# A change to a kernel

A Trainium2 kernel in raw Bass. Each change is traced through the code before it is run; then its result is given, and at the end why.

## The inputs

The reference program's inputs, by name, type and shape:

~~~text
x: float32 [2500, 512]
src: int32 [40000]
dst: int32 [40000]
edge_type_10: int32 [40000]
edge_weight: float32 [40000]
L0_gnn_Wq: float32 [2, 512, 512]
L0_gnn_bq: float32 [2, 512]
L0_gnn_Wk: float32 [2, 512, 512]
L0_gnn_bk: float32 [2, 512]
L0_gnn_Wv: float32 [2, 512, 512]
L0_gnn_bv: float32 [2, 512]
L0_gnn_Ws: float32 [2, 512, 512]
L0_gnn_bs: float32 [2, 512]
L0_gnn_W1: float32 [512, 1024]
L0_gnn_b1: float32 [1024]
L0_gnn_W2: float32 [1024, 512]
L0_gnn_b2: float32 [512]
L0_gnn_ln_g: float32 [512]
L0_gnn_ln_b: float32 [512]
~~~

## The kernel

This version passes the check below. Parts that the changes do not touch are left out, as marked.

~~~python
import concourse.bass as bass
from concourse import mybir
from contextlib import ExitStack
F32 = mybir.dt.float32
F32R = mybir.dt.float32r
U8 = mybir.dt.uint8
BF16 = mybir.dt.bfloat16
I32 = mybir.dt.int32
ALU = mybir.AluOpType
ACT = mybir.ActivationFunctionType
AX = mybir.AxisListType
P = 128
NODES, EDGES, C, HEADS, LAYERS = 2500, 40000, 512, 8, 2
HID = 2 * C
D = C // HEADS
# ... lines 16 to 23 left out
FINE = FINE_ROWS + BLOCKS - 1
# ... lines 25 to 29 left out
CHUNKS = P // HEADS
CT = -(-FINE // CHUNKS)
SCORED = CT * CHUNKS
SLOTS = CT * P
# ... lines 34 to 41 left out
RING, V_RING = HALF, BODY
# ... lines 43 to 57 left out
BIG = 1e30
# ... lines 59 to 69 left out
    def sb(self, name, shape, dt=F32):
        return self.stack.enter_context(self.nc.sbuf_tensor(f"{self.tag}_{name}", shape, dt))
    def ps(self, name, shape):
        return self.stack.enter_context(self.nc.psum_tensor(f"{self.tag}_{name}", shape, F32))
    def sem(self, name):
        self.sems.append(self.nc.alloc_semaphore(f"{self.tag}_{name}"))
        return self.sems[-1]
# ... lines 77 to 81 left out
    def link(ins):
        count[0] += 1
        ins.then_inc(sem, 1)
        eng.wait_ge(sem, count[0])
# ... lines 86 to 92 left out
        ph = Phase(nc, stack, "const")
# ... lines 94 to 118 left out
def first_keys(nc, k):
    with ExitStack() as stack:
        ph = Phase(nc, stack, "keys0")
# ... lines 122 to 140 left out
        first, size, begins, ends_at = (ph.sb(n, [P, BLOCKS]) for n in ("first", "size", "begins", "ends_at"))
# ... lines 142 to 145 left out
        before, sizes_before = ph.sb("before", [P, BLOCKS, BLOCKS]), ph.sb("sizes_before", [P, 2, BLOCKS, BLOCKS])
# ... lines 147 to 176 left out
        QUART = 512 // P
        QUARTS = -(-CT // QUART)
        xt_ps = [ph.ps(f"xt_ps{i}", [P, C]) for i in range(2)]
        out_ps = [ph.ps(f"out_ps{i}", [P, C]) for i in range(2)]
        big = ph.ps("big", [P, 3 * 512])
# ... lines 182 to 188 left out
        turned, hi_ready, lo_ready, product, out_done = (ph.sem(n) for n in ("turned", "hi_ready", "lo_ready", "product", "out_done"))
# ... lines 190 to 214 left out
        with nc.Block() as block:
# ... lines 216 to 261 left out
            def _(pool):
                pool.wait_ge(w_hi, 1)
                nc.gpsimd.tensor_tensor(k.wq[1][:], raw[:, 1], k.wq[0][:].bitcast(F32), ALU.subtract).then_inc(w_lo, 1)
# ... lines 265 to 287 left out
            def _(pe):
                def turn(b):
# ... lines 290 to 295 left out
                    last.then_inc(turned, 1)
                def turn_tables():
# ... lines 298 to 301 left out
                    for which, table in enumerate((fine_src, key)):
                        for g in range(FINE_GROUPS):
                            last = nc.tensor.transpose(fine_pair(which, g), table[:, g, :], k.ident[:])
                    last.then_inc(tables_turned, 1)
                def turn_steps():
                    pe.wait_ge(edges_cast, 2)
                    pe.wait_ge(own_known, 1)
                    pe.wait_ge(keys_copied, QUARTS)
                    for i in range(2):
                        for g in range(FINE_GROUPS):
                            n, m = P // TPS, MIXED_GROUP
                            nc.tensor.matmul(rows_ps[:, i, g * n:(g + 1) * n], of_entry[0][:, g, i:i + 1],
                                             k.ident[:, 0:P:TPS], start=True, stop=True)
                            nc.tensor.matmul(mixed_ps[:, i, g * m:(g + 1) * m], of_entry[0][:, g, i:i + 1],
                                             k.ident[:, 1:P:TPS * BODY], start=True, stop=True)
                    for which, table in enumerate((src_f, local)):
                        for g in range(FINE_GROUPS):
                            last = nc.tensor.transpose(pair(which, g), table[:, g, :], k.ident[:])
                    last.then_inc(steps_turned, 1)
                def turn_keys(n):
# ... lines 322 to 326 left out
                    for g in range(n * QUART, min((n + 1) * QUART, CT)):
                        last = nc.tensor.transpose(key_ps[:, n % 2, (g % QUART) * P:(g % QUART + 1) * P],
                                                   key8_all[:, g * P:(g + 1) * P], k.ident[:])
                    last.then_inc(keys_turned, 1)
                def turn_ends():
                    pe.wait_ge(keys_copied, QUARTS)
                    nc.tensor.matmul(key_ps[0:1, 0, 0:P], key_s[:, 0:1], k.ident[:], start=True, stop=True)
                    nc.tensor.matmul(key_ps[0:1, 0, P:2 * P], key_s[:, SLOTS - 1:SLOTS], k.ident[:],
# ... lines 335 to 365 left out
            def _(act):
                def load_x(b):
                    act.dma_start(x[:, b % XS, :], k.x[b * P:(b + 1) * P, :]).then_inc(x_in[b % XS], 16)
                def high_part(b):
                    act.wait_ge(turned, b + 1)
# ... lines 371 to 377 left out
                def copy_keys(n):
                    at = slice(n * QUART * P, min((n + 1) * QUART, CT) * P)
# ... lines 380 to 387 left out
                def spread_keys():
                    act.wait_ge(tables_taken, 1)
                    nc.scalar.copy(key8, by_chunk.unsqueeze(3).to_broadcast([P, CT, CHUNKS, HEADS])).then_inc(keys_ready, 1)
# ... lines 391 to 404 left out
                for i in range(len(bias_rows)):
                    at = slice(32 * i, 32 * i + 1)
# ... lines 407 to 426 left out
            def _(dve):
                v = nc.vector
                link = chain(dve, steps)
                numbers = k.iota_row[:, 0:BLOCKS]
                def low_part(b):
                    dve.wait_ge(hi_ready, b + 1)
                    v.tensor_tensor(flat_xt(b, 1), xt_ps[b % 2][:], flat_xt(b, 0).bitcast(F32), ALU.subtract).then_inc(lo_ready, 1)
# ... lines 434 to 441 left out
                def low_rows():
                    dve.wait_ge(rows_hi, 1)
                    for i in range(len(bias_rows)):
                        at = slice(32 * i, 32 * i + 1)
                        last = v.tensor_tensor(rows_lo[at, :], rows_raw[at, :], k.bias[at, :].bitcast(F32), ALU.subtract)
                    last.then_inc(rows_split, 1)
                def count_below(first, stop):
                    for b in range(first, stop):
                        last = v.tensor_scalar(below[:, b, :], dst_f[:], float(b * P), 0.0, ALU.is_lt, ALU.add,
# ... lines 451 to 453 left out
                def sizes():
# ... lines 455 to 458 left out
                    link(v.tensor_scalar(stop[:], start[:, 1:], float((1 << SHIFT) - 1), None, ALU.add))
                    link(v.tensor_scalar(rows_i[:], start_i[:, 0:BLOCKS], SHIFT, None, ALU.logical_shift_right))
                    link(v.tensor_copy(first[:], rows_i[:]))
# ... lines 462 to 464 left out
                    link(v.tensor_tensor(size[:], stop[:], first[:], ALU.subtract))
                    link(v.tensor_tensor(size[:], size[:], passed[:], ALU.mult))
                square = lambda a, axis: a.unsqueeze(axis).to_broadcast([P, BLOCKS, BLOCKS])
                def ranks():
                    v.tensor_copy(rows_i[:], size[:])
                    link(v.scalar_tensor_tensor(rank[:], size[:], float(P), numbers, ALU.mult, ALU.subtract))
                    link(v.tensor_tensor(before[:], square(rank[:], 1), square(rank[:], 2), ALU.is_gt))
                    v.tensor_reduce(place[:], before[:], AX.X, ALU.add)
                def begins_of_blocks():
                    link(v.tensor_tensor(sizes_before[:, 0], before[:], square(size[:], 1), ALU.mult))
                    link(v.tensor_reduce(begins[:], sizes_before[:, 0], AX.X, ALU.add))
                    link(v.tensor_tensor(ends_at[:], begins[:], size[:], ALU.add))
                def active_blocks(u, at, first_at, stop_at):
# ... lines 478 to 481 left out
                    link(v.tensor_tensor(active[u][:], active[u][:], begun[u][:], ALU.mult))
                def pick(u, at):
                    n = WHAT[u]
                    for g in range(FINE_GROUPS):
                        last = v.tensor_tensor(picked[u][:, g], active[u][:, g].unsqueeze(1).to_broadcast([P, n, OWNERS[u]]),
                                               of_block[u][:], ALU.mult)
# ... lines 488 to 491 left out
                    link(v.tensor_scalar(row_no[u][:], row_no[u][:], float(FINE_ROWS - 1), 0.0, ALU.min, ALU.max))
                    v.tensor_copy(row_i[u][:], row_no[u][:]).then_inc(rows_known, 1)
                    v.tensor_scalar(block_lo[u][:], of_entry[u][:, :, n - 1], float(BLOCKS * P), None, ALU.add).then_inc(lo_known, 1)
                def tiles_of_places():
                    for g in range(FINE_GROUPS):
                        last = v.tensor_scalar(number[:, g:g + 1], k.iota_col[:], float(g * P), None, ALU.add)
                    v.tensor_copy(of_block[1][:, 0, :], place[:])
                    v.tensor_tensor(of_block[1][:, 1, :], first[:], begins[:], ALU.subtract)
                    link(v.tensor_scalar(of_block[1][:, 2, :], numbers, float(P), float(-BLOCKS * P), ALU.mult, ALU.add))
                    active_blocks(1, number[:], begins[:], ends_at[:])
                    pick(1, number[:])
                def lone_tiles():
                    link(v.tensor_scalar(rows_i[:], rows_i[:], 1, None, ALU.logical_shift_right))
                    link(v.tensor_copy(share[:, 1], rows_i[:]))
                    link(v.tensor_scalar(share[:, 1], share[:, 1], float(TPS), None, ALU.mult))
                    v.tensor_tensor(before[:], square(rank[:], 1), square(rank[:], 2), ALU.is_lt)
                    v.tensor_copy(share_first[:, 1], first[:])
                    link(v.tensor_tensor(share[:, 0], size[:], share[:, 1], ALU.subtract))
                    v.tensor_tensor(share_first[:, 0], first[:], share[:, 1], ALU.add)
                    for u in range(2):
                        last = v.tensor_tensor(sizes_before[:, u], before[:], square(share[:, u], 1), ALU.mult)
# ... lines 513 to 515 left out
                    v.tensor_scalar(share_begins[:, 1], share_begins[:, 1], float(LONE), None, ALU.add)
                    link(v.tensor_reduce(pairs[:], share[:, 0], AX.X, ALU.add))
                    link(v.tensor_scalar(pairs[:], pairs[:], float(TPS - 1), None, ALU.add))
# ... lines 519 to 522 left out
                def entries_of_steps():
                    m = TPS * BODY
                    for u in range(2):
                        last = v.tensor_scalar(mixed[:, u], number[:], float(m - TPS + TPS * u), None, ALU.add)
# ... lines 527 to 530 left out
                    v.tensor_scalar(skipped[:], mixed[:, 0], pairs[:, 0:1], float(-TPS), ALU.min, ALU.mult)
                    v.tensor_scalar(lone[:], mixed[:, 0], pairs[:, 0:1], None, ALU.is_lt)
                    link(v.tensor_tensor(mixed[:, 1], mixed[:, 1], mixed[:, 0], ALU.subtract))
                    link(v.tensor_tensor(lone[:], lone[:], mixed[:, 1], ALU.mult))
                    link(v.tensor_scalar(mixed[:, 0], mixed[:, 0], float(TPS - m + TPS), float(-LONE), ALU.mult, ALU.add))
                    link(v.tensor_tensor(lone[:], lone[:], mixed[:, 0], ALU.mult))
                    link(v.scalar_tensor_tensor(at_entry[:], number[:], float(LONE), skipped[:], ALU.add, ALU.add))
                    link(v.tensor_tensor(at_entry[:], at_entry[:], lone[:], ALU.add))
                def rows_of_steps():
                    u_of = lambda n: of_block[0][:, n, :].rearrange("p (u b) -> p u b", u=2)
                    both = lambda a: a.unsqueeze(1).to_broadcast([P, 2, BLOCKS])
                    v.tensor_scalar(u_of(0), both(numbers), order[:, 0:1], None, ALU.subtract)
                    link(v.tensor_tensor(u_of(2), share_first[:], share_begins[:], ALU.subtract))
                    v.tensor_scalar(u_of(3), both(numbers), float(P), float(-BLOCKS * P), ALU.mult, ALU.add)
                    link(v.tensor_tensor(sizes_before[:, 0, 0, :], begins[:], first[:], ALU.subtract))
# ... lines 546 to 549 left out
                def scores_of_steps():
                    link(v.tensor_tensor(of_entry[0][:, :, 1], of_entry[0][:, :, 1], at_entry[:], ALU.add))
                    v.tensor_scalar(of_entry[0][:, :, 0], of_entry[0][:, :, 0], order[:, 0:1], None, ALU.add)
                    link(v.tensor_scalar(of_entry[0][:, :, 1], of_entry[0][:, :, 1], 1.0, float(SCORED), ALU.add, ALU.min))
                def order_of_blocks():
                    places = place[:].unsqueeze(1).to_broadcast([P, BLOCKS, BLOCKS])
                    link(v.tensor_tensor(before[:], places, numbers.unsqueeze(2).to_broadcast([P, BLOCKS, BLOCKS]), ALU.is_equal))
                    link(v.tensor_tensor(before[:], before[:], numbers.unsqueeze(1).to_broadcast([P, BLOCKS, BLOCKS]), ALU.mult))
                    link(v.tensor_reduce(order[:], before[:], AX.X, ALU.add))
                    v.tensor_copy(k.order_row[:], order[0:1, :])
                def own_edges(out, dst, inside, lo, groups):
                    for g in range(groups):
                        last = v.tensor_scalar(out[:, g, :], dst[:, g, :], lo[:, g:g + 1], None, ALU.subtract)
                    link(last)
                    link(v.tensor_scalar(inside, out, 0.0, None, ALU.is_ge))
                    link(v.scalar_tensor_tensor(inside, out, float(P), inside, ALU.is_lt, ALU.mult))
                def only_own(out, of, inside, none):
                    link(v.scalar_tensor_tensor(out, of, float(-none), inside, ALU.add, ALU.mult))
                    return v.tensor_scalar(out, out, float(none), None, ALU.add)
# ... lines 569 to 598 left out
                def mark_starts():
                    dve.wait_ge(keys_copied, QUARTS)
                    v.memset(starts[:, 0:1], 0.0)
                    v.memset(starts[:, SLOTS:SLOTS + 1], 0.0)
                    link(v.tensor_tensor(starts[:, 1:SLOTS], key_s[:, 1:SLOTS], key_s[:, 0:SLOTS - 1], ALU.not_equal))
                def scale_starts():
                    v.tensor_scalar(fresh, starts, -BIG, None, ALU.mult).then_inc(fresh_known, 1)
                    v.tensor_copy(ends[:, 0:1], key_s[:, 0:1])
                    link(v.tensor_copy(ends[:, 1:2], key_s[:, SLOTS - 1:SLOTS]))
                def mark_first():
                    v.tensor_scalar(of_first, key_s, ends[:, 0:1], -BIG, ALU.not_equal, ALU.mult).then_inc(others_known, 1)
                def mark_last():
                    v.tensor_scalar(of_last, key_s, ends[:, 1:2], -BIG, ALU.not_equal, ALU.mult).then_inc(others_known, 1)
                def link_chunks():
                    dve.wait_ge(ends_turned, 1)
                    v.tensor_copy(row_first[:], key_ps[0:1, 0, 0:P].rearrange("p (c h) -> p h c", h=HEADS))
                    for t in (goes_on, k.link_f, k.link_b, k.seed_b):
                        v.memset(t[:], 0.0)
                    link(v.tensor_copy(row_last[:], key_ps[0:1, 0, P:2 * P].rearrange("p (c h) -> p h c", h=HEADS)))
                    v.tensor_tensor(whole_chunk[:], row_first[:], row_last[:], ALU.is_equal)
                    link(v.tensor_tensor(goes_on[:, :, 1:], row_first[:, :, 1:], row_last[:, :, 0:CHUNKS - 1], ALU.is_equal))
                    a, b = slice(1, CHUNKS), slice(0, CHUNKS - 1)
                    v.tensor_tensor(k.link_f[:, :, a], goes_on[:, :, a], whole_chunk[:, :, b], ALU.mult)
                    v.tensor_tensor(k.link_b[:, :, b], goes_on[:, :, a], whole_chunk[:, :, a], ALU.mult)
                    v.tensor_copy(k.seed_b[:, :, b], goes_on[:, :, a])
                    link(v.tensor_copy(k.seed_f[:], goes_on[:]))
                    for t in (k.link_f, k.link_b, k.seed_f, k.seed_b):
                        v.tensor_scalar(t[:], t[:], -1.0, BIG, ALU.add, ALU.mult)
                def weight_low(i):
                    dve.wait_ge(w_hi, i)
                    v.tensor_tensor(split_at[i][1][:], raw[:, i % 2], split_at[i][0][:].bitcast(F32), ALU.subtract)
# ... lines 630 to 672 left out
                for i in range(2):
                    dve.wait_ge(k_hi, i + 1)
                    v.tensor_tensor(w_k[1][:, half(i)], raw[:, 0, half(i)], w_k[0][:, half(i)].bitcast(F32),
                                    ALU.subtract).then_inc(k_lo, 1)
# ... lines 677 to 714 left out
def score(nc, k, layer):
    with ExitStack() as stack:
        ph = Phase(nc, stack, f"score{layer}")
# ... lines 718 to 755 left out
        with nc.Block() as block:
# ... lines 757 to 838 left out
            def _(pe):
                pe.sem_inc(q_ready, RING)
                def product(item, u, half):
# ... lines 842 to 853 left out
                    at = slice(32 * which, 32 * which + 2)
# ... lines 855 to 894 left out
            def _(dve):
                def multiply(step, s, times):
# ... lines 897 to 899 left out
                    nc.vector.tensor_tensor(prod[:, s % PRODS], q_ps[s % 2][:], rows[:, s % RING], ALU.mult
                                            ).then_inc(multiplied, 1)
                def add_up(n, step, s):
                    dve.wait_ge(multiplied, step)
                    nc.vector.tensor_reduce(
                        k.edge[:, bass.ds(n * TPS + 1, TPS), :],
                        prod[:, s % PRODS].rearrange("p t (h d) -> p t h d", d=D), AX.X, ALU.add
                    ).then_inc(dve_summed, 1)
                def q_low(place):
                    dve.wait_ge(q_high, place + 1)
                    nc.vector.tensor_tensor(q_at(place, 1), new_q[:], q_at(place, 0).bitcast(F32), ALU.subtract
# ... lines 911 to 922 left out
                def weight_low(i):
                    dve.wait_ge(w_hi, i + 1)
                    nc.vector.tensor_tensor(split_at[i][1][:], w_raw[:, i], split_at[i][0][:].bitcast(F32), ALU.subtract
                                            ).then_inc(w_lo, 1)
                def body(it, sides, weights=False):
                    for h in range(len(sides)):
# ... lines 929 to 933 left out
                        for s in range(steps):
                            before, step = step, dve.snap(n + (s + RING + 1))
# ... lines 936 to 939 left out
                            if s > 0:
                                add_up(n + s - 1, before, s - 1)
# ... lines 942 to 957 left out
            def _(act):
# ... lines 959 to 965 left out
                def one_hot(pair, part, slot, times):
                    act.wait_ge(local_in[part], 16 * times)
                    nc.scalar.activation(hot[:, slot, :], local[:, part, :], ACT.Square, bias=k.iota_col[:, 0:1], scale=-1.0
                                         ).then_inc(squared, 1)
                    act.wait_ge(squared, pair + 1)
                    nc.scalar.activation(hot[:, slot, :], hot[:, slot, :].bitcast(F32), ACT.Relu, bias=k.ones[:, 0:1], scale=-1.0
# ... lines 972 to 1004 left out
def soften_collect(nc, k, layer):
    more = layer + 1 < LAYERS
    with ExitStack() as stack:
        ph = Phase(nc, stack, f"coll{layer}")
        ph.sb("rows_room", [P, V_RING, TPS, C])
        rows = k.v_ring
        seeds = [ph.sb(f"seeds{i}", [1, HEADS, CHUNKS]) for i in range(2)]
        carry = [ph.sb(f"carry{i}", [1, HEADS, CHUNKS]) for i in range(2)]
        carry_ch = [ph.sb(f"carry_ch{i}", [1, CHUNKS, HEADS]) for i in range(2)]
# ... lines 1014 to 1016 left out
        with ExitStack() as early:
            others = [early.enter_context(nc.sbuf_tensor(f"coll{layer}_others{i}", [P, SLOTS], BF16)) for i in range(2)]
        hot = ph.sb("hot", [P, HOTS, HOT_STEPS * TPS, P])
        ev = ph.sb("ev", [P, EVS, TPS, AGG])
        e_now = ph.sb("e_now", [P, 2, HALF * TPS, HEADS])
        assert HOTS * HOT_STEPS * TPS * P + EVS * TPS * AGG + 2 * HALF * TPS * HEADS >= 2 * SLOTS
# ... lines 1023 to 1028 stand in the diff
        if more:
            w_k = [ph.sb(f"w_k_{part}", [P, KC, C], F32R) for part in ("hi", "lo")]
            with ExitStack() as once:
                raw = once.enter_context(nc.sbuf_tensor("coll_raw", [P, 2, KC // 2, C], F32))
                rows_raw = once.enter_context(nc.sbuf_tensor("coll_rows_raw", [BIASES, C], F32))
                rows_hi, rows_lo = (once.enter_context(nc.sbuf_tensor(f"coll_rows_{part}", [BIASES, C], F32R)) for part in ("hi", "lo"))
# ... lines 1035 to 1038 left out
            half_rows = lambda i: slice(i * KC // 2, (i + 1) * KC // 2)
# ... lines 1040 to 1043 left out
        big, small, cols = flat_banks[:, 0:6 * 512], banks[:, 6, 0:2 * P], banks[:, 6, 2 * P:2 * P + 2]
        n_sums = 2 if more else 3
        sums = [banks[:, 2 * i:2 * i + 2, 0:AGG // 2] for i in range(n_sums)]
        sum_slots = [u % n_sums for u in range(USES)]
        def uses_since(u):
            return next(d for d in range(1, USES + 1) if sum_slots[(u - d) % USES] == sum_slots[u])
        def uses_before(half):
            return USES * (half // 2) + half % 2 * (HALF + 1)
# ... lines 1052 to 1058 stand in the diff
        less_max, raised, back, steps = ph.sem("less_max"), ph.sem("raised"), ph.sem("back"), ph.sem("steps")
        e_known, cleared, fresh_in = ph.sem("e_known"), ph.sem("cleared"), ph.sem("fresh_in")
        gathered_before = [layer * -(-(STEPS - r) // V_RING) for r in range(V_RING)]
        first_index = ph.sem("first_index")
        index_in = [ph.sem(f"index_in{i}") for i in range(TURNS)]
        asked = ph.sem("asked")
        tables_up = ph.sem("tables_up")
# ... lines 1066 to 1084 left out
        scores = k.edge[:, 1:SCORED + 1, :].rearrange("p (c g) h -> p g c h", g=CT)
        flat = lambda x: x[:].rearrange("p h c -> p (h c)")
        flip = lambda x: x[:, ::-1]
        QUART = 4
        QUARTS = -(-CT // QUART)
        back_bank = lambda n: big[:, n % 4 * 512:(n % 4 + 1) * 512]
# ... lines 1091 to 1095 left out
        with nc.Block() as block:
# ... lines 1097 to 1102 left out
            def _(sp):
                n = HALF * TPS
                sp.wait_ge(k.marks_out, 16 * 3)
                sp.dma_start(fresh[:, 0:SLOTS + 1], k.fresh_d).then_inc(fresh_in, 16)
# ... lines 1107 to 1151 left out
                else:
                    sp.wait_ge(e_known, QUARTS)
                    for i in range(2):
                        load_raw(0, i)
                    for i, b in enumerate(bias_rows):
# ... lines 1157 to 1177 left out
                    store_xt(BLOCKS - 1, (BLOCKS - 1) % 2)
                    store_k(BLOCKS - 2, (BLOCKS - 2) % 2)
                    store_k(BLOCKS - 1, (BLOCKS - 1) % 2)
                    for u in range(2):
                        sp.wait_ge(xt_stored[u], 16 * (BLOCKS // 2))
# ... lines 1183 to 1191 stand in the diff
                nc.tensor.matmul(small[0:1, P:2 * P], bwd[:, 0:1], k.ident[:], start=True, stop=True).then_inc(ends_turned, 1)
                pe.wait_ge(carry_ready, 1)
                for i in range(2):
# ... lines 1195 to 1207 stand in the diff
                    for c in range(KC):
                        last = nc.tensor.transpose(xt_ps[:, c * P:(c + 1) * P], x[:, c * P:(c + 1) * P], k.ident[:])
                    last.then_inc(x_turned, 1)
                def key_product(j, u, items):
                    for i in items:
# ... lines 1213 to 1260 left out
                    key_product(BLOCKS - 1, 1, range(SIDE))
            @block.vector
            def _(dve):
                dve.sem_inc(ev_dve, USES)
                link = chain(dve, steps)
# ... lines 1266 to 1277 stand in the diff
                scan(flip(bwd), flip(after), flip(fwd), -BIG).then_inc(ends_ready, 1)
                dve.wait_ge(ends_turned, 1)
                a, b = slice(1, CHUNKS), slice(0, CHUNKS - 1)
                last_f = small[0:1, 0:P].rearrange("p (c h) -> p h c", h=HEADS)
                first_b = small[0:1, P:2 * P].rearrange("p (c h) -> p h c", h=HEADS)
                link(v.tensor_tensor(seeds[0][:, :, a], last_f[:, :, b], k.seed_f[:, :, a], ALU.add))
                link(v.tensor_tensor(seeds[1][:, :, b], first_b[:, :, a], k.seed_b[:, :, b], ALU.add))
                link(scan(flat(carry[0]), flat(k.link_f), flat(seeds[0]), -BIG))
                link(scan(flip(flat(carry[1])), flip(flat(k.link_b)), flip(flat(seeds[1])), -BIG))
                v.tensor_copy(carry_ch[0][:], carry[0][:].rearrange("p h c -> p c h"))
                v.tensor_copy(carry_ch[1][:], carry[1][:].rearrange("p h c -> p c h")).then_inc(carry_ready, 1)
                dve.wait_ge(carry_turned, 1)
# ... lines 1290 to 1296 stand in the diff
                                               ).then_inc(first_met, 1)
                    if 0 < n <= QUARTS:
                        at = quarters[n - 1]
# ... lines 1300 to 1309 stand in the diff
                                            local_now[:, bass.ds(pair * n, n)].unsqueeze(2).to_broadcast([P, n, P]),
                                            ALU.is_equal).then_inc(hot_ready, 1)
                def place_e(half, u):
                    dve.wait_ge(e_taken, half + 1)
                    nc.vector.tensor_copy(e_ps[:, u], e_now[:, u]).then_inc(e_placed, 1)
                def weigh(n, s, times, half):
# ... lines 1316 to 1318 left out
                    nc.vector.tensor_tensor(
                        ev[:, s % EVS, :, 0:C].rearrange("p t (h d) -> p t h d", d=D),
                        rows[:, s % V_RING].rearrange("p t (h d) -> p t h d", d=D),
                        e_ps[:, s // HALF, s % HALF * TPS:(s % HALF + 1) * TPS, :].unsqueeze(3).to_broadcast([P, TPS, HEADS, D]),
                        ALU.mult).then_inc(ev_dve, 2 if s == 0 else 1)
# ... lines 1324 to 1330 left out
                def weight_low(m, i):
                    dve.wait_ge(w_hi, 2 * m + i + 1)
                    hi, lo = (part[:, half_rows(i)] for part in split_at[m])
                    v.tensor_tensor(lo, raw[:, i], hi.bitcast(F32), ALU.subtract).then_inc(w_lo, 1)
                def rows_low():
                    dve.wait_ge(rows_high, 1)
                    v.tensor_tensor(rows_lo[:], rows_raw[:], rows_hi[:].bitcast(F32), ALU.subtract).then_inc(rows_split, 1)
                def assemble(j, own, part):
                    sums_at, total = (block_sums(own)[:, at] for at in (slice(0, C), slice(C, AGG)))
# ... lines 1340 to 1343 left out
                    elif part == 1:
                        dve.wait_ge(x_steps, 3 * j + 2)
                        wait_from(dve, x_turned, j)
                        v.tensor_tensor(x[:].rearrange("p (h d) -> p h d", h=HEADS), sums_at.rearrange("p (h d) -> p h d", h=HEADS),
                                        inv[:].unsqueeze(2).to_broadcast([P, HEADS, D]), ALU.mult).then_inc(x_steps, 1)
                    else:
                        dve.wait_ge(x_steps, 3 * j + 3)
                        dve.wait_ge(skip_in, 16 * (j + 1))
                        v.tensor_tensor(x[:], x[:], skip[:], ALU.add).then_inc(x_ready, 1)
                def low_part(j, u):
                    dve.wait_ge(hi_ready, j + 1)
                    v.tensor_tensor(flat_xt(u, 1), xt_ps, flat_xt(u, 0).bitcast(F32), ALU.subtract).then_inc(lo_ready, 1)
                dve.sem_inc(summed, EVS)
                dve.sem_inc(added, USES + n_sums)
                if more:
                    dve.sem_inc(lo_ready, 1)
                dve.wait_ge(tables_up, 1)
                dve.wait_ge(less_max, QUARTS)
                one_hot(0, 0)
                one_hot(1, 1)
                dve.wait_ge(cleared, 1)
                place_e(0, 0)
                weigh(0, 0, 1, 0)
                weigh(1, 1, 1, 0)
                for pair in range(2, HOTS - 1):
                    one_hot(pair, pair)
                def body(it, blocks, weights, n_steps=BODY):
# ... lines 1371 to 1419 left out
            def _(act):
                act.sem_inc(ev_act, USES)
                nc.scalar.activation(k.work[:], k.ones[:, 0:1].to_broadcast([P, BLOCKS * AGG]), ACT.Copy, scale=0.0
                                     ).then_inc(cleared, 1)
                for n in range(QUARTS + 1):
# ... lines 1425 to 1431 stand in the diff
                        act.wait_ge(back, n)
                        nc.scalar.activation(scores[:, g:g + m],
                                             back_bank(n - 1)[:, 0:m * P].rearrange("p (g c h) -> p g c h", g=m, h=HEADS),
                                             ACT.Copy).then_inc(e_known, 1)
                def entries(half):
# ... lines 1437 to 1443 left out
                def take_two(entry, other):
                    for i, at in enumerate((entry, other)):
# ... lines 1446 to 1488 left out
                act.wait_ge(e_known, QUARTS)
# ... lines 1490 to 1514 left out
def finish(nc, k):
# ... lines 1516 to 1519 left out
    with ExitStack() as stack:
        ph = Phase(nc, stack, "mlp")
# ... lines 1522 to 1532 left out
        inv = ph.sb("inv", [P, GB, HEADS])
# ... lines 1534 to 1538 left out
        PIECES = 4
        with ExitStack() as early:
            raw_t = early.enter_context(nc.sbuf_tensor("mlp_raw", [P, PIECES, KC, C], F32))
        h_hi = ph.sb("h_hi", [P, FC, GN], F32R)
        h_lo = ph.sb("h_lo", [P, FC, GN], F32R)
        raw = [raw_t[:, i] for i in range(PIECES)]
# ... lines 1545 to 1550 left out
        raw_in = [ph.sem(f"raw_in{i}") for i in range(PIECES)]
# ... lines 1552 to 1555 left out
        y_ready, turned, y_hi, y_lo = ph.sem("y_ready"), ph.sem("turned"), ph.sem("y_hi"), ph.sem("y_lo")
# ... lines 1557 to 1560 left out
        with nc.Block() as block:
            @block.sync
            def _(sp):
# ... lines 1564 to 1581 left out
                for i in range(1, PIECES):
# ... lines 1583 to 1602 left out
            def _(pool):
                def y_plus_b2(g):
                    for i in range(GB):
                        pool.wait_ge(turned, GB * g + i + 1)
                        nc.gpsimd.tensor_tensor(y[:, g % 2, i, :], y[:, g % 2, i, :], b2[:], ALU.add).then_inc(y_b2, 1)
                def h_low(g):
                    for f in range(FC):
                        pool.wait_ge(h_taken, 2 * (FC * g + f + 1))
                        nc.gpsimd.tensor_tensor(h_lo[:, f, :], h_all[:, f % 2, :], h_hi[:, f, :].bitcast(F32),
                                                ALU.subtract).then_inc(h_split, 1)
# ... lines 1613 to 1618 left out
                for i in (0, 1):
                    pool.wait_ge(w_hi, i + 1)
                    nc.gpsimd.tensor_tensor(split[i][1], raw[i], split[i][0].bitcast(F32), ALU.subtract).then_inc(w1_lo, 1)
# ... lines 1622 to 1632 left out
            def _(dve):
# ... lines 1634 to 1639 left out
                def after(m):
                    dve.wait_ge(steps, m)
                def inverse_root(scale):
                    roots[0] += 1
                    dve.wait_ge(std_known, roots[0])
                    return mark(v.reciprocal(scale[:, 1], scale[:, 0]))
                def first_norms(g):
                    par = g % 2
                    group = k.work[:, GB * g * AGG:GB * (g + 1) * AGG].rearrange("p (i n) -> p i n", n=AGG)
                    by_head = lambda t: t.rearrange("p i (h d) -> p i h d", d=D)
                    if g > 0:
                        dve.wait_ge(y_ready, GB * g)
                    after(mark(v.tensor_scalar(inv[:], group[:, :, C:AGG], 1e-16, None, ALU.add)))
                    after(mark(v.reciprocal(inv[:], inv[:])))
                    if g >= 2:
                        dve.wait_ge(z_taken, GB * (g - 1))
                    after(mark(v.tensor_tensor(by_head(y[:, par]), by_head(group[:, :, 0:C]),
                                               inv[:].unsqueeze(3).to_broadcast([P, GB, HEADS, D]), ALU.mult)))
                    dve.wait_ge(skip_in, 16 * (g + 1))
                    after(mark(v.tensor_tensor(y[:, par], y[:, par], skip[:], ALU.add)))
                    dve.sem_inc(skip_free, 1)
                    done = [mark(v.bn_stats(y_stats[:, i], y[:, par, i, :])) for i in range(GB)]
                    for i in range(GB):
                        after(done[i])
# ... lines 1664 to 1668 left out
                    def gains(i):
                        done[i] = mark(v.scalar_tensor_tensor(y[:, par, i, :], y[:, par, i, :], y_mean_var[:, i, 0:1], gain[:],
                                                              ALU.subtract, ALU.mult))
                    def shifts(i):
                        after(done[i])
                        v.scalar_tensor_tensor(y[:, par, i, :], y[:, par, i, :], y_scale[:, 1, i:i + 1], shift[:],
                                               ALU.mult, ALU.add).then_inc(y_ready, 1)
                    if g == 0:
                        gains(0)
                        gains(1)
                        after(scaled)
# ... lines 1680 to 1688 left out
                    else:
                        for i in range(GB):
                            gains(i)
                        after(scaled)
                        for i in range(GB):
                            shifts(i)
                def y_low(g, i):
                    b = GB * g + i
                    dve.wait_ge(y_hi, b + 1)
                    v.tensor_tensor(yt_lo[:, :, i * P:(i + 1) * P], yt_ps[i % 2][:].rearrange("p (c n) -> p c n", c=KC),
                                    yt_hi[:, :, i * P:(i + 1) * P].bitcast(F32), ALU.subtract).then_inc(y_lo, 1)
                def moments(b):
                    j = b % 2
                    after(mark(v.bn_stats(z_stats[:, j], z[:, b % ZS, :])))
# ... lines 1703 to 1715 left out
                def last_norms(pair):
                    g = pair[0] // GB
                    known = [0, 0]
                    after(inverse_root(z_scale))
                    for n, b in enumerate(pair):
                        at = z[:, b % ZS, :]
                        known[n] = mark(v.scalar_tensor_tensor(at, at, z_mean_var[:, b % 2, 0:1], gain[:], ALU.subtract, ALU.mult))
                    dve.wait_ge(enc_ready, 2 * (g + 1))
                    for n, b in enumerate(pair):
                        after(known[n])
                        at = z[:, b % ZS, :]
                        known[n] = mark(v.scalar_tensor_tensor(at, at, z_scale[:, 1, b % 2:b % 2 + 1], enc[:, b % GB, :], ALU.mult, ALU.add))
                    for n, b in enumerate(pair):
                        after(known[n])
# ... lines 1730 to 1732 left out
                    after(inverse_root(z_scale))
                    for n, b in enumerate(pair):
                        at = z[:, b % ZS, :]
                        v.tensor_scalar(at, at, z_mean_var[:, b % 2, 0:1], z_scale[:, 1, b % 2:b % 2 + 1],
                                        ALU.subtract, ALU.mult).then_inc(out_ready, 1)
                first_norms(0)
                for i in (2, 3):
                    dve.wait_ge(w_hi, i + 1)
                    v.tensor_tensor(split[i][1], raw[i], split[i][0].bitcast(F32), ALU.subtract).then_inc(w2_lo, 1)
# ... lines 1742 to 1764 left out
            def _(act):
                roots = [0]
                def root(scale, mean_var):
                    roots[0] += 1
                    act.wait_ge(var_known, roots[0])
                    nc.scalar.activation(scale[:, 0], mean_var[:, :, 1], ACT.Sqrt, bias=k.eps[:, 0:1]).then_inc(std_known, 1)
                def y_high(g, blocks):
                    for i in blocks:
                        act.wait_ge(turned, GB * g + i + 1)
# ... lines 1774 to 1810 left out
            def _(pe):
                def turn(g, i):
# ... lines 1813 to 1816 left out
                    for c in range(KC):
                        last = nc.tensor.transpose(yt_ps[i % 2][:, c * P:(c + 1) * P],
                                                   y[:, g % 2, i, c * P:(c + 1) * P], k.ident[:])
                    last.then_inc(turned, 1)
                def hidden_pair(f, half):
                    at = slice(half * 2 * P, (half + 1) * 2 * P)
# ... lines 1823 to 1844 left out
                def result(g, i):
# ... lines 1846 to 1848 left out
                    at = slice(i * P, (i + 1) * P)
                    for f in range(FC):
# ... lines 1851 to 1854 left out
                        for n, (a, w) in enumerate(((h_hi, w2[0]), (h_hi, w2[1]), (h_lo, w2[0]))):
# ... lines 1856 to 1867 left out
def graph_attention(nc, x, src, dst, Wq, bq, Wk, bk, Wv, bv, Ws, bs, W1, b1, W2, b2, ln_g, ln_b, out):
# ... lines 1869 to 1874 left out
    k.others_d = [nc.dram_tensor(f"other_segments{i}", [P, SLOTS], BF16).ap() for i in range(2)]
    k.fresh_d = nc.dram_tensor("segment_starts", [P, SLOTS + 1], BF16).ap()
    k.xt_d = nc.dram_tensor("x_turned", [ROWS, 2 * C], F32).ap()
    k.local_d = nc.dram_tensor("local_dst", [FINE_TABLE * P], U8).ap()
    with ExitStack() as stack:
        ph = Phase(nc, stack, "all")
        k.ident, k.iota_row, k.ones = (ph.sb(n, [P, P]) for n in ("ident", "iota_row", "ones"))
# ... lines 1882 to 1884 left out
        with ExitStack() as graph:
# ... lines 1886 to 1891 left out
            k.link_f, k.link_b, k.seed_f, k.seed_b = (gr.sb(n, [1, HEADS, CHUNKS], BF16)
# ... lines 1893 to 1898 left out
            k.edge = gr.sb("edge", [P, SCORED + 2, HEADS])
# ... lines 1900 to 1932 left out
~~~

## The check

Each version is built for the chip and then run in the instruction-level simulator with its race detector on. The run must end, and the outputs must be finite and agree with the reference within bounds. A version can fail by a data race, a semaphore race, a deadlock, NaN or inf, wrong values, a read of memory that it has not written, or a refusal by the build. The simulator fills memory that was never written with NaN and refuses most reads of bytes that still belong to an earlier tile. The race detector takes semaphore waits and drains, with what follows from them, as order. Queue order serves between TensorE's matmuls and transposes, except in the row-tile case below; on another engine it does not order a compute instruction's write after an earlier compute instruction's read, whatever the distance. It also counts as data races, when nothing orders them, two engines on one PSUM bank and 32-partition quadrant, reads included; two matmuls from different row tiles of one tiling mode into one bank and quadrant; and two Pool instructions in which different Q7 cores both read or both write the same 16 partitions, the cores being counted from each operand's start partition. A wait on an engine's compute instruction covers its earlier compute instructions. Most reads of SBUF or PSUM bytes last written under another tensor's name are refused, padding included.

## Change 1, to the kernel above

~~~diff
--- before.py
+++ after.py
@@ -1023,6 +1023,7 @@
         local_now = ph.sb("local_now", [P, TILES])
         order_up = ph.sb("order_up", [1, BLOCKS], I32)
         inv = ph.sb("inv", [P, HEADS])
+        minus_ident = ph.sb("minus_ident", [P, P])
         with ExitStack() as early:
             fresh, fwd, bwd = (early.enter_context(nc.sbuf_tensor(f"coll{layer}_{n}", [P, w], dt))
                                for n, w, dt in (("fresh", SLOTS + 2, BF16), ("fwd", SLOTS, F32), ("bwd", SLOTS, F32)))
@@ -1052,7 +1053,7 @@
         out_ps, xt_ps = [banks[:, 4, :], banks[:, 5, :]], banks[:, 6, :]
         e_ps = banks[:, 7, 0:2 * HALF * TPS * HEADS].rearrange("p (u t h) -> p u t h", u=2, h=HEADS)
         iota_ps = banks[:, 7, 512 - P:512]
-        sorted_out, turned = ph.sem("sorted_out"), ph.sem("turned")
+        turned = ph.sem("turned")
         ends_ready, ends_turned = ph.sem("ends_ready"), ph.sem("ends_turned")
         carry_ready, carry_turned = ph.sem("carry_ready"), ph.sem("carry_turned")
         first_met, max_known, others_in = ph.sem("first_met"), ph.sem("max_known"), ph.sem("others_in")
@@ -1183,9 +1184,8 @@
                         sp.wait_ge(k_stored[u], 16 * (BLOCKS // 2))
             @block.tensor
             def _(pe):
-                pe.wait_ge(sorted_out, 1)
                 for g in range(CT):
-                    last = nc.tensor.transpose(big[:, g * P:(g + 1) * P], fwd[:, g * P:(g + 1) * P], k.ident[:])
+                    last = nc.tensor.transpose(big[:, g * P:(g + 1) * P], scores[:, g], k.ident[:])
                 last.then_inc(turned, 1)
                 pe.wait_ge(ends_ready, 1)
                 nc.tensor.matmul(small[0:1, 0:P], fwd[:, SLOTS - 1:SLOTS], k.ident[:], start=True, stop=True)
@@ -1195,13 +1195,19 @@
                     last = nc.tensor.matmul(cols[:, i:i + 1], carry_ch[i][:].rearrange("p c h -> p (c h)"),
                                             k.ones[0:1, 0:1], start=True, stop=True)
                 last.then_inc(carry_turned, 1)
-                for n, g in enumerate(range(0, CT, QUART)):
-                    pe.wait_ge(raised, n + 1)
-                    if n >= 4:
-                        pe.wait_ge(e_known, n - 3)
-                    for i in range(g, min(g + QUART, CT)):
-                        last = nc.tensor.transpose(back_bank(n)[:, (i - g) * P:(i - g + 1) * P], bwd[:, i * P:(i + 1) * P], k.ident[:])
-                    last.then_inc(back, 1)
+                for n in range(QUARTS + 1):
+                    if n < QUARTS:
+                        at = slice(n * QUART * P, min((n + 1) * QUART, CT) * P)
+                        pe.wait_ge(max_known, n + 1)
+                        nc.tensor.matmul(big[:, at], minus_ident[:], bwd[:, at], start=False, stop=True).then_inc(less_max, 1)
+                    if n > 0:
+                        g = (n - 1) * QUART
+                        pe.wait_ge(raised, n)
+                        if n > 4:
+                            pe.wait_ge(e_known, n - 4)
+                        for i in range(g, min(g + QUART, CT)):
+                            last = nc.tensor.transpose(back_bank(n - 1)[:, (i - g) * P:(i - g + 1) * P], bwd[:, i * P:(i + 1) * P], k.ident[:])
+                        last.then_inc(back, 1)
                 def turn(j):
                     pe.wait_ge(x_ready, j + 1)
                     pe.wait_ge(lo_ready, j + 1)
@@ -1266,12 +1272,12 @@
                 v = nc.vector
                 scan = lambda out, flags, data, first: v.tensor_tensor_scan(out, flags, data, first, ALU.add, ALU.max)
                 before, after = fresh[:, 0:SLOTS], fresh[:, 1:SLOTS + 1]
-                v.tensor_copy(fwd[:].rearrange("p (g c h) -> p g c h", g=CT, h=HEADS), scores).then_inc(sorted_out, 1)
                 for t in seeds:
                     v.memset(t[:], -BIG)
                 v.tensor_copy(order_up[:], flip(k.order_row[:]))
                 v.tensor_copy(local_now[:], k.local_t[:, 0:TILES]).then_inc(tables_up, 1)
-                link(v.tensor_copy(iota_ps, k.iota_row[:]))
+                v.tensor_copy(iota_ps, k.iota_row[:])
+                link(v.tensor_scalar(minus_ident[:], k.ident[:], -1.0, None, ALU.mult))
                 dve.wait_ge(turned, 1)
                 dve.wait_ge(fresh_in, 16)
                 link(scan(fwd[:], before, big[:, 0:SLOTS], -BIG))
@@ -1290,7 +1296,7 @@
                 link(v.tensor_copy(carry_col[:], cols[:, 0:2]))
                 dve.wait_ge(others_in, 32)
                 quarters = [slice(g * P, min(g + QUART, CT) * P) for g in range(0, CT, QUART)]
-                for n in range(QUARTS + 2):
+                for n in range(QUARTS + 1):
                     if n < QUARTS:
                         at = quarters[n]
                         v.scalar_tensor_tensor(bwd[:, at], others[0][:, at], carry_col[:, 0:1], bwd[:, at], ALU.add, ALU.max
@@ -1300,10 +1306,6 @@
                         dve.wait_ge(first_met, n)
                         v.scalar_tensor_tensor(bwd[:, at], others[1][:, at], carry_col[:, 1:2], bwd[:, at], ALU.add, ALU.max
                                                ).then_inc(max_known, 1)
-                    if n > 1:
-                        at = quarters[n - 2]
-                        dve.wait_ge(max_known, n - 1)
-                        v.tensor_tensor(fwd[:, at], big[:, at], bwd[:, at], ALU.subtract).then_inc(less_max, 1)
                 def one_hot(pair, slot):
                     n = HOT_STEPS * TPS
                     nc.vector.tensor_tensor(hot[:, slot], iota_ps.unsqueeze(1).to_broadcast([P, n, P]),
@@ -1425,7 +1427,7 @@
                     if n < QUARTS:
                         at = slice(n * QUART * P, min((n + 1) * QUART, CT) * P)
                         act.wait_ge(less_max, n + 1)
-                        nc.scalar.activation(bwd[:, at], fwd[:, at], ACT.Exp, scale=float(D) ** -0.5).then_inc(raised, 1)
+                        nc.scalar.activation(bwd[:, at], big[:, at], ACT.Exp, scale=float(D) ** -0.5).then_inc(raised, 1)
                     if n > 0:
                         g = (n - 1) * QUART
                         m = min(QUART, CT - g)
~~~

### Trace

1. The hunks in order.
 - `minus_ident`, SBUF [P, P] F32, 512 bytes per partition, is added before the `early` tensors.
 - Semaphore `sorted_out` is dropped.
 - TensorE: the wait on `sorted_out` goes, and the transposes into `big` read `scores[:, g]` instead of `fwd`.
 - TensorE: the back loop runs `QUARTS + 1` trips. A new matmul `big[:, at] += minus_ident.T @ bwd[:, at]` with `start=False` increments `less_max`, and the back transposes move one trip later.
 - VectorE: the copy of `scores` into `fwd` goes, and the product that makes `minus_ident` is added under `link`.
 - VectorE: the loop is one trip shorter, and the subtraction into `fwd` (its wait on `max_known` and its increment of `less_max`) goes.
 - ScalarE: the Exp reads `big[:, at]` instead of `fwd[:, at]`.

2. Sizes. `CHUNKS` is 16 and `QUART` is 4, so a full quarter is 4 × 128 = 512 fp32 columns, or 2 KiB: one bank. `big` is `flat_banks[:, 0:6 * 512]`, so quarter n lies in bank n. `FINE_ROWS` is left out. About 313 rows of 128 edges plus 19 would give `FINE` near 332 and `CT` near 21, hence `QUARTS` near 6 with a last quarter of 128 columns. The steps use that as an illustration; whenever CT is at least 4, a full bank exists.

3. Can TensorE read `scores` without `sorted_out`? The removed wait ordered TensorE behind VectorE's copy, and `k.edge` was written in an earlier block. In this block the old VectorE code wrote `iota_ps` in bank 7 with no wait on earlier users of that bank, and ScalarE wrote `k.work` likewise, which points to order at the block boundary. The boundary code is not printed, so no finding rests here. The later ScalarE write to `scores` is ordered: transposes → `turned` → scans → `max_known` → `less_max` → `raised` → `back` → that write.

4. Is `scores[:, g]` a legal operand? It is [P, 16, 8]: partitions from dim 0, then a step of CT × 8 elements and a run of 8. All later dims stay inside the partition, and the count is 128. A stepped SBUF operand of TensorE already stands in `k.ident[:, 0:P:TPS]`. Whether the transpose builder takes a three-dimensional input against a two-dimensional output is not printed, so a refusal stays a small open risk.

5. `minus_ident`: who writes it first? `link(v.tensor_scalar(minus_ident[:], k.ident[:], -1.0, None, ALU.mult))` does, on VectorE. TensorE reads it after `max_known >= 1`, a later VectorE increment, so its bytes are written and ordered. The unlinked `iota_ps` copy just before is covered by that same link's wait, since a wait on an engine's instruction covers earlier ones. Both matmul operands are fp32 and the width is at most 512 columns.

6. Semaphores, run by hand with QUARTS = 6.
 - TensorE n=0: waits `max_known >= 1`, sets `less_max` 1.
 - ScalarE n=0: passes, sets `raised` 1.
 - TensorE n=1: `max_known >= 2`, `less_max` 2, `raised >= 1`, `back` 1.
 - ScalarE n=1: `less_max >= 2`, `raised` 2, `back >= 1`, `e_known` 1.
 - TensorE n=5: `less_max` 6, `raised >= 5`, `e_known >= 1`, `back` 5 into bank 0.
 - TensorE n=6: `raised >= 6`, `e_known >= 2`, `back` 6 into bank 1. ScalarE's trip 6 then finishes.

 VectorE's loop waits only on `first_met`, its own. No cycle appears.

7. Bank conflicts? The matmul of trip n writes bank n while ScalarE may read bank n-1 or an older back bank. VectorE's only read of `big`, the forward scan, precedes `max_known`. The back transpose into bank n-1 waits `raised >= n`, so the Exp has left it. On reuse, bank 0 for n=5 waits `e_known >= 1`, which is the copy out of bank 0. The banks are kept apart.

8. Writes over live SBUF. The Exp writes `bwd[:, at]` after `less_max >= n + 1`, which follows the matmul that reads it. `one_hot` may write over `others`; VectorE waits `less_max >= QUARTS`, raised by TensorE after all of `max_known`, so its reads of `others` are covered.

9. Does the accumulate find the scores to add to? The matmul has `start=False`, so each column adds where the written-bit is set and overwrites where it is clear. The bits come from the transposes into `big[:, g * P:(g + 1) * P]`. The Trainium skill's PSUM page states that a first-flagged TensorE write clears the bits of the whole 2 KiB bank in the quadrants it writes, data untouched, then sets only its own columns; it also says an fp32 transpose sets its bits, and describes four 128×128 transposes packed in a bank, each with the first flag, as fine only because nothing accumulates. The transpose call is given no flag here, so it is taken to begin its own group; without that it would add onto old PSUM contents, and the printed first scan reads it as a plain transpose.

10. Bank 0 by hand. g=0 clears bits 0–511 and sets 0–127. g=1 clears the bank and sets 128–255. g=2 leaves 256–383 set. g=3 leaves only 384–511. Data of all four remain, so VectorE's scan reads correct scores. Then `matmul(big[:, 0:512], minus_ident, bwd[:, 0:512], start=False)` overwrites columns 0–383 with `-bwd` and adds only in 384–511. Banks 1 to 4 behave alike; a last quarter holding one transpose comes out right. No VectorE write can set the bits in between.

11. Effect. Three quarters of the slots in full banks hold -max instead of score - max. Their Exp gives exp(-max/8), the same for every edge of a segment and head, and inconsistent with the entries in the fourth quarter. Attention weights become wrong in both layers. For ordinary scores the exponent is moderate and the result finite. Padding slots' scores are not printed: a large negative maximum there would make Exp overflow, a lesser possibility of inf.

12. Weighing. Waits, bank use and lifetimes hold on the printed lines. The operand shape in step 4 and the transpose's flag are unprinted builder matters. The certain fault under the stated PSUM rule is the lost scores of step 10, met on every schedule without any error being raised. The forecast is finite outputs that disagree with the reference.

Verdict before the run: it gives wrong values (chance of passing: 14 in 100).

### Result

The version was refused by the build.

~~~text
AssertionError: matmul: the stationary operand (lhsT) lowers to [[2704, 128], [168, 16], [1, 8]], which must be a [K, M] pattern with exactly one free dimension (got 3 dims including the partition dim); slice or rearrange lhsT so its free dims merge (the compiler back end: "RHS AP can only have one free dimension")
  line 1932, in kernel: graph_attention(nc, out=out, **args)
  line 1912, in graph_attention: soften_collect(nc, k, layer)
  line 1185, in soften_collect: @block.tensor
  line 1188, in _: last = nc.tensor.transpose(big[:, g * P:(g + 1) * P], scores[:, g], k.ident[:])
~~~

## Trying a fix

Step 4 left the operand shape open; the message settles it. The transpose's input is the stationary operand. `scores[:, g]` lowers to rows of 2704 = (336 + 2) × 8 elements, 16 chunks at step 168 = 21 × 8, and 8 heads at step 1. The two free dimensions cannot merge, so CT is 21 and the changed transpose line is refused. A repair must give each group one free dimension of 128 columns. Slicing by chunk or head would scatter the output partitions, so the copy into `fwd` and its `sorted_out` wait return. Behind it waits step 10's fault: the subtracting matmul needs written-bits on whole banks. Identity matmuls supply them, with `start` only on each bank's first group: later groups find clear bits, overwrite and set them. The subtraction stays on TensorE.

~~~diff
--- before.py
+++ after.py
@@ -1054,5 +1054,5 @@
         e_ps = banks[:, 7, 0:2 * HALF * TPS * HEADS].rearrange("p (u t h) -> p u t h", u=2, h=HEADS)
         iota_ps = banks[:, 7, 512 - P:512]
-        turned = ph.sem("turned")
+        sorted_out, turned = ph.sem("sorted_out"), ph.sem("turned")
         ends_ready, ends_turned = ph.sem("ends_ready"), ph.sem("ends_turned")
         carry_ready, carry_turned = ph.sem("carry_ready"), ph.sem("carry_turned")
@@ -1185,6 +1185,8 @@
             @block.tensor
             def _(pe):
+                pe.wait_ge(sorted_out, 1)
                 for g in range(CT):
-                    last = nc.tensor.transpose(big[:, g * P:(g + 1) * P], scores[:, g], k.ident[:])
+                    last = nc.tensor.matmul(big[:, g * P:(g + 1) * P], fwd[:, g * P:(g + 1) * P], k.ident[:],
+                                            start=g % QUART == 0, stop=True)
                 last.then_inc(turned, 1)
                 pe.wait_ge(ends_ready, 1)
@@ -1273,4 +1275,5 @@
                 scan = lambda out, flags, data, first: v.tensor_tensor_scan(out, flags, data, first, ALU.add, ALU.max)
                 before, after = fresh[:, 0:SLOTS], fresh[:, 1:SLOTS + 1]
+                v.tensor_copy(fwd[:].rearrange("p (g c h) -> p g c h", g=CT, h=HEADS), scores).then_inc(sorted_out, 1)
                 for t in seeds:
                     v.memset(t[:], -BIG)
~~~

The stationary operand becomes 128 contiguous columns of `fwd`, ordered by `sorted_out`. In banks 0 to 4 the four groups leave all 512 columns marked, and bank 5 has one group, so every score receives its `-bwd`. The scan still overwrites `fwd` only after `turned`. The new risks are how the simulator treats `start=False` over old bank contents and after `stop=True`, and one more semaphore. The traced waits and banks hold, so a pass is likely. Chance of passing: 82 in 100.

The patched version stopped with an error in the simulator.

~~~text
RuntimeError: I-5840: start=False matmul into coll0_banks outside an open accumulation group in that PSUM bank (none started, already stopped, or the data belongs to another group): missing start=True?
~~~

### A second try, on top of the first

The refused operand is gone; the first try's patch fell short on the group it built. I-5840 rejects a `start=False` matmul into `coll0_banks` outside an open group. In the patched lines g=0 has `start=True, stop=True`, so g=1 already continues a stopped group. Change 1's `minus_ident` matmul, which added onto stopped writes, would meet the same rule. Leaving the group open would make VectorE scan it before it is stopped. One repair puts both terms in one group per quarter, nothing read between. So the plain transposes return, and `fwd`, free once `ends_turned` is met, takes the turned scores from `big`. Each trip then opens its bank with `k.ident` times `fwd` and closes it with `minus_ident` times `bwd`, both over all columns of `at`.

~~~diff
--- before.py
+++ after.py
@@ -1187,6 +1187,5 @@
                 pe.wait_ge(sorted_out, 1)
                 for g in range(CT):
-                    last = nc.tensor.matmul(big[:, g * P:(g + 1) * P], fwd[:, g * P:(g + 1) * P], k.ident[:],
-                                            start=g % QUART == 0, stop=True)
+                    last = nc.tensor.transpose(big[:, g * P:(g + 1) * P], fwd[:, g * P:(g + 1) * P], k.ident[:])
                 last.then_inc(turned, 1)
                 pe.wait_ge(ends_ready, 1)
@@ -1202,4 +1201,5 @@
                         at = slice(n * QUART * P, min((n + 1) * QUART, CT) * P)
                         pe.wait_ge(max_known, n + 1)
+                        nc.tensor.matmul(big[:, at], k.ident[:], fwd[:, at], start=True, stop=False)
                         nc.tensor.matmul(big[:, at], minus_ident[:], bwd[:, at], start=False, stop=True).then_inc(less_max, 1)
                     if n > 0:
@@ -1288,4 +1288,5 @@
                 dve.wait_ge(ends_turned, 1)
                 a, b = slice(1, CHUNKS), slice(0, CHUNKS - 1)
+                v.tensor_copy(fwd[:], big[:, 0:SLOTS])
                 last_f = small[0:1, 0:P].rearrange("p (c h) -> p h c", h=HEADS)
                 first_b = small[0:1, P:2 * P].rearrange("p (c h) -> p h c", h=HEADS)
~~~

Each quarter is now an ordinary two-matmul group of at most 512 columns, stopped before ScalarE reads it. The copy into `fwd` follows the backward scan and TensorE's last-column read through `ends_turned`, and the later `max_known` increments cover it for TensorE, which writes `big` only afterwards. No semaphore count and no space changes. What remains is a left-out user of `fwd`, or fp32 products differing slightly from a subtraction; both look small. Chance of passing: 88 in 100.

The patched version passed the check.

The run confirms the packed operand and a closed two-matmul group per quarter; it was not made on a chip. The patch cures the fault for the check and keeps the subtraction on TensorE. It gives up the direct read of `scores`, and adds a second VectorE copy and one matmul per quarter. The two copies stand where the kernel before the change had one copy and the subtraction, so VectorE again goes over all slots twice for them. One reason in the first try, "Slicing by chunk or head would scatter the output partitions", is true of a head slice and false of a chunk slice. A chunk slice fills eight adjacent partitions, mostly starting off the 32-partition tile positions.

## Why change 1 failed

The deciding rule is the builder's: outside `perf_mode=DoubleRow`, a stationary operand has exactly one free dimension once its free dims merge. These two merge only if the outer step equals the inner count times the inner step, here 8 × 1 = 8. Before the change, the VectorE copy packed `scores` into `fwd`, and the transpose read 128 adjacent elements of it.

The first try met a second rule, the check's own: a `start=False` matmul called as it is here has to continue a group that is still open in its PSUM bank. `stop=True` closes a group for the simulator, whereas the Trainium skill's PSUM page says that the last flag has no observable effect on the hardware and that the written-bits alone decide between add and overwrite. The old kernel subtracted on VectorE from a finished bank, so it needed neither an open group nor set bits.

On a chip. The build refuses this version, so no program exists and nothing reaches a chip.

The trace in hindsight. Step 4 had the right pattern, "a step of CT × 8 elements and a run of 8", but leaned on "A stepped SBUF operand of TensorE already stands in `k.ident[:, 0:P:TPS]`". That slice has one free dimension and is the moving operand; the refused one has two and is stationary. The printed code pointed to the difference: `carry_ch[i][:].rearrange("p c h -> p (c h)")` merges its free dimensions before it enters a matmul as stationary operand. Step 12 then put the refusal below a value error, although a refusal by the build comes before any value exists.

Steps 9 to 11 looked at the bits and missed the check's group rule. Their loss of scores was not run: the first try replaced the transposes and stopped on the group rule. It follows from the PSUM page's rule if each transpose begins a group, which is not printed. The patched version does not depend on it, since `start=True` with `fwd[:, at]` sets the bits of all columns of the quarter just before `minus_ident` adds.

To carry over. When a change feeds a rearranged view straight to a TensorE transpose in place of a packed copy, treat the view as the stationary operand and check that its free dimensions merge into one. When it also adds onto PSUM with `start=False`, check that earlier matmuls set the written-bits of all its columns, that no later `start=True` in that bank has cleared them and, for this simulator with the matmul called as here, that nothing has stopped the group since.
